# A change to a kernel

A Trainium2 kernel in Tile. Each change is traced through the code before it is run; then its result is given, and at the end why.

## The inputs

From the reference program:

~~~python
kernel_name = 'mk_conv_seq_d2_conv_nchw1024_94f0dd'
~~~

The reference program's inputs, by name, type and shape:

~~~text
x: float32 [4, 1024, 32, 32]
L0_conv_w_qkv: float32 [3072, 1024]
L0_conv_b_qkv: float32 [3072]
L0_conv_q_norm_w: float32 [1024]
L0_conv_k_norm_w: float32 [1024]
L0_conv_w_proj: float32 [1024, 1024]
L0_conv_norm_out_w: float32 [1024]
L1_conv_w1: float32 [256, 1024, 1, 1]
L1_conv_b1: float32 [256]
L1_conv_g1: float32 [256]
L1_conv_be1: float32 [256]
L1_conv_w2: float32 [256, 256, 3, 3]
L1_conv_b2: float32 [256]
L1_conv_g2: float32 [256]
L1_conv_be2: float32 [256]
L1_conv_w3: float32 [1024, 256, 1, 1]
L1_conv_b3: float32 [1024]
L1_conv_g3: float32 [1024]
L1_conv_be3: float32 [1024]
L1_conv_residual_scale: float32 [1]
~~~

## The kernel

This version passes the check below. Parts that the changes do not touch are left out, as marked.

~~~python
from collections import deque
from contextlib import ExitStack
import numpy as np
import concourse.bass as bass
import concourse.tile as tile
from concourse import mybir
from concourse.masks import make_identity
from concourse._compat import with_exitstack
F32 = mybir.dt.float32
AF = mybir.ActivationFunctionType
ALU = mybir.AluOpType
AX = mybir.AxisListType
PSUM = bass.MemoryType.PSUM
DRAM = bass.MemoryType.DRAM
P = 128
B, C, H, W = 4, 1024, 32, 32
N = H * W
NT = C // P
HD = 64
NHP = C // (2 * HD)
CH = 512
NCH = N // CH
FB = P
NFB = C // FB
PL = 256
NPT = PL // P
EPS_RMS = 1e-6
EPS_BN = 1e-5
WQ, WK, WV, WP, W1 = 0, NFB, 2 * NFB, 3 * NFB, 4 * NFB
# ... lines 30 to 34 left out
COL = {}
_at = 0
for _name, _n in _COLS:
    COL[_name] = _at
    _at += _n
NVEC = _at
SWAP = [i ^ 1 for i in range(32)]
NH = NT // 2
NG = NT // 2
QH = P // 4
SUMS = ("S2", "S1", "S3", "S4")
OUTER = ("A11", "A12", "S2", "S3", "S1", "S4", "A22")
TARGET = ("22", "11", "12", "21", "22", "12", "21")
QT = CH // 2
DEN_MIN, DEN_MAX = 1e-9, 1e15
@with_exitstack
def layers_kernel(ctx, tc, x, wblk, w2, w3, vecs, cos, sin, out):
    nc = tc.nc
    flag = ctx.enter_context(tc.tile_pool(name="flag", bufs=1))
    bad = flag.tile([1, 1], mybir.dt.int32, name="bad")
    program(tc, x, wblk, w2, w3, vecs, cos, sin, out, bad)
    shifted = nc.values_load(bad[0:1, 0:1], min_val=0, max_val=P)
    with tc.If(shifted > 0):
        program(tc, x, wblk, w2, w3, vecs, cos, sin, out, None)
@with_exitstack
def program(ctx, tc, x, wblk, w2, w3, vecs, cos, sin, out, bad):
    nc = tc.nc
    u = "f" if bad is not None else "s"
    ctx.enter_context(tc.manual_schedule(engines={mybir.EngineType.PE}))
    const = ctx.enter_context(tc.tile_pool(name=f"const{u}", bufs=1))
    dram = ctx.enter_context(tc.tile_pool(name=f"dram{u}", bufs=1, space=DRAM))
    x1d = dram.tile([NT, P, B * N], F32, name=f"x1d{u}")
    h1d = dram.tile([NPT, P, B * N], F32, name=f"h1d{u}")
    ones = const.tile([P, P], F32, name="ones")
    nc.vector.memset(ones, 1.0)
    eps_rms = const.tile([P, 1], F32, name="eps_rms")
    nc.vector.memset(eps_rms, EPS_RMS)
    eps_q = const.tile([P, 1], F32, name="eps_q")
    nc.vector.memset(eps_q, HD * EPS_RMS)
    eps_bn = const.tile([P, 1], F32, name="eps_bn")
    nc.vector.memset(eps_bn, EPS_BN)
    vec = const.tile([P, NVEC], F32, name="vec")
    nc.gpsimd.dma_start(vec, vecs)
    def col(name, i=0):
        return vec[:, COL[name] + i : COL[name] + i + 1]
    wqk = const.tile([P, NT], F32, name="wqk")
    nc.vector.tensor_tensor(
        wqk, vec[:, COL["qw"] : COL["qw"] + NT], vec[:, COL["kw"] : COL["kw"] + NT], ALU.mult
    )
    alpha = const.tile([P, 1], F32, name="alpha")
    sp = [const.tile([P, 1], F32, name=f"sp{i}") for i in range(5)]
    nc.vector.tensor_scalar(sp[0], col("rs"), -1.0, None, ALU.mult)
    nc.vector.tensor_tensor(sp[0], sp[0], col("rs"), ALU.min)
    nc.scalar.activation(sp[1], sp[0], AF.Exp)
    nc.vector.tensor_scalar(sp[2], sp[1], 1.0, None, ALU.add)
    nc.scalar.activation(sp[3], sp[2], AF.Ln)
    nc.vector.tensor_scalar(sp[2], sp[2], -1.0, None, ALU.add)
    nc.vector.tensor_scalar(sp[4], sp[2], 0.0, None, ALU.is_equal)
    nc.vector.tensor_tensor(sp[2], sp[2], sp[4], ALU.add)
    nc.vector.tensor_tensor(sp[3], sp[3], sp[4], ALU.add)
    nc.vector.reciprocal(sp[2], sp[2])
    nc.vector.tensor_tensor(sp[3], sp[3], sp[2], ALU.mult)
    nc.vector.tensor_tensor(sp[3], sp[3], sp[1], ALU.mult)
    nc.vector.tensor_scalar(alpha, col("rs"), 0.0, None, ALU.max)
    nc.vector.tensor_tensor(alpha, alpha, sp[3], ALU.add)
# ... lines 100 to 109 stand in the diff
        wring = s.enter_context(tc.tile_pool(name=f"wring{u}", bufs=8))
        tmp = s.enter_context(tc.tile_pool(name=f"tmp{u}", bufs=4))
        big = s.enter_context(tc.tile_pool(name=f"big{u}", bufs=3))
        acc = s.enter_context(tc.tile_pool(name=f"acc{u}", bufs=2))
        inner = s.enter_context(ExitStack())
        kv = inner.enter_context(tc.tile_pool(name=f"kv{u}", bufs=1))
        xp = inner.enter_context(tc.tile_pool(name=f"xp{u}", bufs=1))
        cosT = tp.tile([P, N], F32, tag="cos", name="cosT")
        sinT = tp.tile([P, N], F32, tag="sin", name="sinT")
        ident = None
        if bad is None:
# ... lines 121 to 123 left out
        half = [slice(c * CH, (c + 1) * CH) for c in range(NCH)]
        psum = {}
        open_pools = ExitStack()
        def psum_for(stage):
            open_pools.close()
            psum.clear()
            sizes = {
                "proj": [("o1", [P, CH], 4), ("o2", [P, CH], 4)],
                "att": [("sc", [P, 2, CH], 3), ("cx", [P, CH], 1), ("dn", [P, CH], 1)],
            }[stage]
            for name, shape, bufs in sizes:
                pool = open_pools.enter_context(
                    tc.tile_pool(name=f"{name}{u}{nc.next_id()}", bufs=bufs, space=PSUM, reuse_waits="tile")
# ... lines 137 to 141 left out
        def temp(name):
            return tmp.tile([P, CH], F32, tag="tmp", name=name)
        def big_temp(name):
            return big.tile([P, N], F32, tag="big", name=name)
        def load_x(b, c, rows=range(NT)):
            for i in rows:
                nc.sync.dma_start(xs[b][:, i, half[c]], x[b, i * P : (i + 1) * P, half[c]])
        def chunk(name):
            return wring.tile([P, NH, P], F32, tag="w", name=name)
        def flat(t):
            return t.rearrange("p a b -> p (a b)")
# ... lines 153 to 156 left out
        def operands(b, base, g, name):
            at = base // NT * NG + g
            if b > 0:
                out = [chunk(f"w_{name}_{o}") for o in SUMS]
                for o, t in enumerate(out):
                    nc.sync.dma_start(flat(t), wd[at, o])
                return out + [block(base, g + NG, 1, f"{name}_21")]
            a11, a12 = (block(base, g, ih, f"{name}_1{ih}") for ih in range(2))
            a21, a22 = (block(base, g + NG, ih, f"{name}_2{ih}") for ih in range(2))
            s1 = chunk(f"w_{name}_s1")
            nc.vector.tensor_tensor(s1, a21, a22, ALU.add)
            nc.vector.tensor_tensor(a21, a11, a21, ALU.subtract)
            nc.vector.tensor_tensor(a11, s1, a11, ALU.subtract)
            nc.vector.tensor_tensor(a12, a12, a11, ALU.subtract)
            spend(4 * TT)
            for o, t in enumerate((a11, s1, a21, a12)):
                nc.gpsimd.dma_start(wd[at, o], flat(t))
            return [a11, s1, a21, a12, a22]
        TT = 0.21
        later, waiting = [], deque()
        pace = {"at": 0, "room": 0.0}
        def spend(cost):
            pace["room"] -= cost
        def after(n, step):
            later.append((pace["at"] + n, step))
        def product_done(share=1.0):
            pace["at"] += share
            pace["room"] = min(pace["room"] + share, 1.2)
            due = [s for at, s in later if at <= pace["at"]]
            later[:] = [(at, s) for at, s in later if at > pace["at"]]
            for step in due:
                step()
            while waiting and pace["room"] > 0:
                next_waiting()
        def next_waiting():
# ... lines 192 to 199 stand in the diff
            b11, b12, b21, b22 = (bs[:, r, h] for r in (at, low) for h in half)
            t1, t2, t4 = (t[:, at, :] for t in ts)
            nc.vector.tensor_tensor(t1, b12, b11, ALU.subtract)
            nc.vector.tensor_tensor(t2, b22, t1, ALU.subtract)
            nc.vector.tensor_tensor(b12, b22, b12, ALU.subtract)
            nc.vector.tensor_tensor(t4, b21, t2, ALU.subtract)
        def queue_sums(ts, bs):
            for i in range(0, NH, 2):
                waiting.append((7 * TT, lambda i=i: sums(ts, bs, i)))
        def project(b, base, bs, ts, outs, bias, squares, tokens, tag, w1=None):
            right = {
                "A11": lambda i: bs[:, i, half[0]], "A12": lambda i: bs[:, i + NH, half[0]],
                "S2": lambda i: ts[1][:, i, :], "S1": lambda i: ts[0][:, i, :],
                "S3": lambda i: bs[:, i, half[1]], "S4": lambda i: bs[:, i + NH, half[1]],
                "A22": lambda i: ts[2][:, i, :],
            }
            def product(o, w, name, first, last):
                r = right[name]
                if not tokens:
                    for i in range(NH):
                        nc.tensor.matmul(
                            o, w[:, i, :], r(i), start=first and i == 0, stop=last and i == NH - 1,
# ... lines 222 to 224 left out
                for t in range(CH // P):
                    at = slice(t * P, (t + 1) * P)
                    for i in range(NH):
                        nc.tensor.matmul(
                            o[:, at], r(i)[:, at], w[:, i, :], start=first and t == 0 and i == 0,
                            stop=last and i == NH - 1, skip_group_check=True,
                        )
            def shaped(o):
                return o.rearrange("p (t f) -> p t f", f=P) if tokens else o
            def take(out, o, c):
                if bias is None or c is None:
                    nc.scalar.copy(out, shaped(o))
                else:
                    nc.scalar.activation(out, o, AF.Identity, bias=col(bias, c))
            def add(out, o, c):
                spend(TT)
                if bias is None:
                    nc.vector.tensor_tensor(out, shaped(o), out, ALU.add)
                else:
                    nc.vector.scalar_tensor_tensor(out, o, col(bias, c), out, ALU.add, ALU.add)
            def add_sbuf(out, t):
                spend(TT)
                nc.vector.tensor_tensor(out, shaped(t), out, ALU.add)
            if w1 is None:
                w1 = [block(base, g, ih, f"{tag}_{b}_{g}_{ih}") for ih in range(2) for g in range(NG)]
            w2, mine = {}, {}
            for g in range(NG):
                o = mine[g] = bank("o1", f"pa_{tag}_{b}_{g}")
                product(o, w1[g], "A11", True, False)
                take(outs(g)[0], o, None)
                product_done()
            for g in range(NG):
                c11 = outs(g)[0]
# ... lines 258 to 264 stand in the diff
            for g in range(NG):
                n = f"{tag}_{b}_{g}"
                _, c12, c21, c22 = outs(g)
                o, w = mine[g], w2[g]
                product(o, w[0], "S2", False, False)
                take(c12, o, None)
                product_done()
                o2 = bank("o2", f"pc_{n}")
                product(o2, w[1], "S1", True, False)
                p5 = temp(f"p5_{n}")
                nc.scalar.activation(p5, o2, AF.Identity, bias=col(bias, g + NG)) if bias else nc.scalar.copy(p5, o2)
                product_done()
                if g + 1 < NG:
                    w2[g + 1] = operands(b, base, g + 1, f"{tag}_{b}_{g + 1}b")
                product(o, w[2], "S3", False, False)
                take(c22, o, None)
                after(1, lambda c22=c22, p5=p5: add_sbuf(c22, p5))
                after(3, lambda c22=c22: squares(c22, 1))
                product_done()
                product(o2, w[3], "S4", False, True)
                after(1, lambda c12=c12, o2=o2, g=g: add(c12, o2, g))
                after(2, lambda c12=c12: squares(c12, 1))
                product_done()
                product(o, w[4], "A22", False, True)
                take(c21, o, g + NG)
                squares(c21, 0)
                product_done()
        def quarters(of, ob, tb, oq, tq, tokens=False):
# ... lines 293 to 331 stand in the diff
                    for i in range(2):
                        at = dict(start=first and q == 0 and i == 0, stop=last and q == 1 and i == 1)
                        if tokens:
                            nc.tensor.matmul(
                                o[:, q].rearrange("p (g f) -> p g f", g=2), r[:, i, q * P : (q + 1) * P],
                                wt[:, :, i, :], skip_group_check=True, **at,
                            )
                        else:
                            nc.tensor.matmul(o[:, q], wt[:, q, i, :], r[:, i, :], skip_group_check=True, **at)
            def b_(k, iq, tq):
                return right(k, iq, tq)
            def inner(k, part):
                t1, t2, t3, t4 = t_[k] = room(k)
                spend(2 * TT)
                if part == 0:
                    nc.vector.tensor_tensor(t1, b_(k, 0, 1), b_(k, 0, 0), ALU.subtract)
                    nc.vector.tensor_tensor(t2, b_(k, 1, 1), t1, ALU.subtract)
                else:
                    nc.vector.tensor_tensor(t3, b_(k, 1, 1), b_(k, 0, 1), ALU.subtract)
                    nc.vector.tensor_tensor(t4, b_(k, 1, 0), t2, ALU.subtract)
            def bank2(kind, name):
                return bank(kind, name).rearrange("p (q e) -> p q e", q=2)
            def target(k, oq, tq):
                ob, tb = (int(i) - 1 for i in TARGET[k])
                return quarters(dest, ob, tb, oq, tq, tokens)
            def part(k, oq, tq):
                return spare(k, oq, tq) if k > 4 else target(k, oq, tq)
            def add(out, a, b):
                spend(TT)
                nc.vector.tensor_tensor(out, a, b, ALU.add)
            def part_done(k, oq, tq):
# ... lines 363 to 367 left out
            def whole(c, h):
                ob, tb = (int(i) - 1 for i in c)
# ... lines 370 to 398 left out
            for k in range(len(OUTER)):
# ... lines 400 to 404 left out
                ob = banks_[k][2] = bank2("o2", f"p5_{n}_{k}")
                mm(ob, w[k][3], t_[k][0], True, False)
                p5 = temp(f"p5_{n}_{k}").rearrange("p (q e) -> p q e", q=2)
                nc.scalar.copy(p5, ob)
# ... lines 409 to 414 left out
                after(2 * H2, lambda k=k, p5=p5: add_to(k, 1, 1, p5))
# ... lines 416 to 419 left out
                mm(ob, w[k][5], b_(k, 1, 1), False, True)
                after(2 * H2, lambda k=k, ob=ob: add_to(k, 0, 1, ob))
                product_done(H2)
                mm(o, w[k][6], t_[k][3], False, True)
                if k > 4:
                    after(2 * H2, lambda k=k, o=o: add(target(k, 1, 0), target(k, 1, 0), o))
                else:
                    nc.scalar.copy(part(k, 1, 0), o)
                after(2 * H2, lambda k=k: outer_done(k))
                product_done(H2)
        def qk_proj(b, base, bs, ts, bias, dst, tag, w1=None, two=None):
            total = acc.tile([P, N], F32, tag="tot", name=f"sq{tag}_{b}")
# ... lines 432 to 438 stand in the diff
                    nc.scalar.activation(total[:, half[c]], at, AF.Square, bias=bias)
# ... lines 440 to 448 stand in the diff
                after(0.5, more)
            if two is None:
                project(b, base, bs, ts, outs, bias, squares, False, tag, w1)
                return total
            def ready(c):
                ob, tb = (int(i) - 1 for i in c)
                for i in range(NG):
# ... lines 456 to 469 stand in the diff
                return [
                    v[:, c * n : (c + 1) * n, f * P : (f + 1) * P] for f in (g, g + NG) for c in range(NCH)
                ]
            project(b, WV, bs, ts, outs, None, lambda *a, **k: None, True, "v")
            return v
        def operand(bs, ts):
            def right(k, iq, tq):
                name = OUTER[k]
                at = slice(2 * iq, 2 * iq + 2), slice(tq * QT, (tq + 1) * QT)
                if name in ("S2", "S1", "A22"):
                    return ts[{"S1": 0, "S2": 1, "A22": 2}[name]][:, at[0], at[1]]
                rb, tb = {"A11": (0, 0), "A12": (1, 0), "S3": (0, 1), "S4": (1, 1)}[name]
                return quarters(bs, rb, tb, iq, tq)
            return right
        def in_place(bs, ts, dest, tokens):
            right = operand(bs, ts)
            def room(k):
                e = [
                    quarters(dest, 1, 0, i, j, tokens) if k < 2 else right(0, i, j)
                    for i in range(2) for j in range(2)
                ]
                if k < 2:
                    e[3 - k] = quarters(dest, 0, 1, 1, 1 - k, tokens)
                    return e[0], e[1], e[2], e[3]
                return e[0], e[1], right(k, 0, 1), e[2 + k % 2]
            def spare(k, oq, tq):
                return right(1, k % 2, 1) if (oq, tq) == (0, 1) else right(1, oq, 0)
            return right, room, spare
        def beside(bs, ts, units):
            def room(k):
                return units[12], units[13], units[14], units[15 if k % 2 == 0 else 0]
# ... lines 501 to 507 stand in the diff
                    nc.tensor.matmul(o, ones, total[:, half[c]], start=True, stop=True)
                    nc.scalar.activation(total[:, half[c]], o, AF.Sqrt, bias=eps, scale=scale)
                after(1, invert)
            def invert():
# ... lines 512 to 547 stand in the diff
            for j in range(2):
                d = slice(j * HD, (j + 1) * HD)
                row = temp(f"row_{n}_{j}")[0:1, :]
                for t in range(CH // P):
                    sc = bank("sc", f"sm_{n}_{j}_{t}")
                    q = q_all[d, hp, c * CH + t * P : c * CH + (t + 1) * P]
                    for kh in range(N // CH):
                        nc.tensor.matmul(sc[:, kh], q, k_all[d, hp, half[kh]], start=True, stop=True)
                    m = acc.tile([P, 1], F32, tag="m", name=f"m_{n}_{j}_{t}")
                    nc.vector.tensor_reduce(m, sc.rearrange("p a k -> p (a k)"), AX.X, ALU.max, negate=True)
                    o = bank("dn", f"mt_{n}_{j}_{t}")
                    nc.tensor.matmul(o[0:1, :P], m, ident, start=True, stop=True)
                    nc.vector.tensor_copy(row[:, t * P : (t + 1) * P], o[0:1, :P])
                rows.append(row)
            return rows
        def mean_of_v(q_all, c, hp, w):
# ... lines 564 to 577 stand in the diff
                    p = probs_[:, t]
                    sc = bank("sc", f"sc_{n}_{t}")
                    for j in range(2):
                        d = slice(j * HD, (j + 1) * HD)
                        nc.tensor.matmul(
                            sc[:, j], k_all[d, hp, t * P : (t + 1) * P], q_all[d, hp, at],
                            start=True, stop=bad is not None,
                        )
                    if bad is None:
                        for j in range(2):
                            nc.tensor.matmul(sc[:, j], ones[0:1, :], rows[j], start=False, stop=True)
                    nc.scalar.activation(p, sc, AF.Exp)
                    if t == 1:
                        nc.vector.tensor_tensor(d_, probs[0], p, ALU.add)
                    elif t > 1:
                        nc.vector.tensor_tensor(d_, d_, p, ALU.add)
                    probs.append(p)
                o = bank("cx", f"cx_{n}")
                for t in range(N // P):
                    for j in range(2):
                        h0 = (2 * hp + j) * HD
                        nc.tensor.matmul(
                            o[j * HD : (j + 1) * HD, :], v[:, t, h0 : h0 + HD], probs[t][:, j],
# ... lines 601 to 611 stand in the diff
                for i, d_ in enumerate(sums_):
# ... lines 613 to 630 stand in the diff
                nc.vector.scalar_tensor_tensor(y, y, col("ow", f), total[:, at], ALU.mult, ALU.mult)
                nc.gpsimd.dma_start(y, x[b, f * P : (f + 1) * P, at], accum_op=ALU.add)
                nc.gpsimd.dma_start(x1d[f, :, b * N + at.start : b * N + at.stop], y)
            def then(c):
                if last:
# ... lines 636 to 642 stand in the diff
            o = bank("o2", f"c1_{b}_{c}_{f}")
            for i in range(NT):
                ih, ii = divmod(i, NH)
                nc.tensor.matmul(
                    o, w[f][ih][:, ii, :], ys[:, i, half[c]], start=(i == 0), stop=(i == NT - 1)
                )
                if i == NH - 1:
                    product_done()
            h = temp(f"h1_{b}_{c}_{f}")
            nc.scalar.activation(h, o, AF.Identity, bias=col("b1", f))
            def stats():
                nc.vector.bn_stats(h1stats[:, f, b * NCH + c, :], h)
                nc.sync.dma_start(h1d[f, :, b * N + c * CH : b * N + (c + 1) * CH], h)
                if then is not None:
                    then()
            after(1, stats)
            product_done()
        def norm_of(stats, g, be, name):
# ... lines 661 to 663 left out
            nc.scalar.activation(sc, mv[:, 1:2], AF.Sqrt, bias=eps_bn)
            nc.vector.reciprocal(sc, sc)
            nc.vector.tensor_tensor(sc, sc, g, ALU.mult)
            sh = st.tile([P, 1], F32, tag=f"sh{name[0]}", name=f"sh_{name}")
            nc.vector.tensor_tensor(sh, mv[:, 0:1], sc, ALU.mult)
            nc.vector.tensor_tensor(sh, be, sh, ALU.subtract)
            return sc, sh
        uw = {}
        def queue_filters():
            raw = t_tiles("w2")
            taps = w2.rearrange("p (c k f) -> p c k f", c=NPT, k=9)
            for dy in range(3):
                for dx, slot in enumerate((0, 1, 3)):
                    nc.sync.dma_start(
                        raw[dy][:, slot, :].rearrange("p (c f) -> p c f", c=NPT), taps[:, :, 3 * dy + dx, :]
                    )
            two = [tp.tile([P, 2, CH], F32, tag=n, name=f"u2_{n}") for n in ("cos", "sin")]
            def sums_of(g0, g1, g2, new):
                nc.vector.tensor_tensor(new, g0, g2, ALU.add)
                nc.scalar.mul(g1, g1, 0.5)
                nc.vector.scalar_tensor_tensor(g1, new, 0.5, g1, ALU.mult, ALU.add)
                nc.vector.tensor_tensor(new, new, g1, ALU.subtract)
            for dy in range(3):
                r = raw[dy]
                waiting.append((3 * TT, lambda r=r: sums_of(r[:, 0], r[:, 1], r[:, 3], r[:, 2])))
            for h in range(2):
                js = slice(2 * h, 2 * h + 2)
                waiting.append(
                    (6 * TT, lambda h=h, js=js: sums_of(*(raw[dy][:, js] for dy in range(3)), two[h]))
                )
# ... lines 694 to 701 stand in the diff
        def t_tiles(b):
            return [tp.tile([P, NH, CH], F32, tag=f"T{i}", name=f"t{i}_{b}") for i in range(3)]
        def v_room(name):
            return kv.tile([P, N // P, C], F32, tag="v", name=name)
        vector_and_act = {mybir.EngineType.DVE, mybir.EngineType.Activation}
        regions = ExitStack()
        regions.enter_context(tc.manual_schedule(engines=vector_and_act))
        psum_for("proj")
        xs = {0: x_tile(0)}
        ts = {0: t_tiles(0)}
        w1 = [block(WQ, 0, 0, "q_0_0_0")]
        load_x(0, 0, range(NH))
        w1 += [block(WQ, g, 0, f"q_0_{g}_0") for g in range(1, NG)]
        load_x(0, 0, range(NH, NT))
# ... lines 716 to 722 stand in the diff
            units = [flat(room[:, i // 2 : i // 2 + 1, :])[:, half[i % 2]] for i in range(16)]
            units = [t.rearrange("p (q e) -> p q e", q=2) for t in units]
            q_all = kv.tile([P, NT, N], F32, tag="q", name=f"q_{b}")
            two = (0, *beside(xs[b], ts[b], units)) if b > 0 else None
            tq = qk_proj(b, WQ, xs[b], ts[b], "bq", q_all, "q", w1 if b == 0 else None, two)
            rope(b, q_all, tq, eps_q, HD / C, None, "q", flat(room[:, 2:3, :]), b == 0)
            if b == 1:
                w = conv1_weights(b)
                for c in range(NCH):
                    for f in range(NPT):
                        conv1(b - 1, f, c, w, yt[b - 1])
            k_all = kp.tile([P, NT, N], F32, tag="k", name=f"k_{b}")
            tk = qk_proj(b, WK, xs[b], ts[b], "bk", k_all, "k")
# ... lines 736 to 783 stand in the diff
            o_norm(b, ty, yt[b], b == B - 1)
        back[B - 2] = kv.tile([P, NT, N], F32, tag="q", name="back")
        read_back(B - 2)
        w = conv1_weights("last")
        for b in (B - 3, B - 2):
            for c in range(NCH):
                for f in range(NPT):
                    conv1(b, f, c, w, back[b])
        rest()
        if bad is not None:
            dt = temp("dens")
            nc.sync.dma_start(dt, dens)
            lim = [const.tile([P, 1], F32, name=f"lim{i}") for i in range(2)]
# ... lines 797 to 800 left out
            nc.vector.tensor_tensor(lim[0], lim[0], lim[1], ALU.mult)
        inner.close()
        vp = s.enter_context(tc.tile_pool(name=f"vp{u}", bufs=1, reuse_waits="tile"))
        hx = s.enter_context(tc.tile_pool(name=f"hx{u}", bufs=3, reuse_waits="tile"))
# ... lines 805 to 814 left out
        def fill(b, i):
            nc.scalar.activation(
                pad[i][:, 1 : H + 1, 1 : W + 1], h1[b, i].rearrange("p (a c) -> p a c", a=H), AF.Relu,
                bias=n1[i][1], scale=n1[i][0],
# ... lines 819 to 862 left out
        for f in range(NPT):
            for c in range(NCH):
                then = (first_channels, other_channels)[f] if c == NCH - 1 else None
# ... lines 866 to 868 left out
        ps = s.enter_context(tc.tile_pool(name=f"ps2{u}", bufs=8, space=PSUM, reuse_waits="tile"))
# ... lines 870 to 935 left out
        for b in range(B):
# ... lines 937 to 963 left out
            if b == 0:
                for k in range(NPT):
                    for g in range(NT // NH):
                        src = w3.rearrange("p (k f) -> p k f", k=NPT)
# ... lines 968 to 989 left out
            stats = st.tile([P, B * NCH, nc.vector.BN_STATS_DIM], F32, tag="s3", name=f"s3_{f}")
# ... lines 991 to 1017 left out
def _rope_tables():
# ... lines 1019 to 1031 left out
    pair = (np.arange(P) % HD) // 2
    sign = np.where(np.arange(P) % 2 == 0, -1.0, 1.0).astype(np.float32)
    cos = np.cos(ang).astype(np.float32).T[pair]
    sin = np.sin(ang).astype(np.float32).T[pair] * sign[:, None]
# ... lines 1036 to 1039 left out
def kernel(**inputs):
# ... lines 1041 to 1047 left out
    bias = l0["b_qkv"].reshape(3, C)
# ... lines 1049 to 1054 left out
    cos, sin = _rope_tables()
# ... lines 1056 to 1068 left out
    for name, v in given.items():
        v = np.ascontiguousarray(v)
        arrays[f"in_{name}_dram"] = v
        args.append(nc.dram_tensor(f"in_{name}_dram", v.shape, mybir.dt.from_np(v.dtype), kind="ExternalInput").ap())
    args.append(nc.dram_tensor("out_0_dram", (B, C, N), F32, kind="ExternalOutput").ap())
# ... lines 1074 to 1077 left out
~~~

## The check

Each version is built for the chip and then run in the instruction-level simulator with its race detector on. The run must end, and the outputs must be finite and agree with the reference within bounds. A version can fail by a data race, a semaphore race, a deadlock, NaN or inf, wrong values, a read of memory that it has not written, or a refusal by the build. The simulator fills memory that was never written with NaN and refuses most reads of bytes that still belong to an earlier tile. Tile gives a tile its slot at its first write; tiles of one tag take their slots in the order in which the code first writes them, while other ready work may be reordered; a deadlock over slots is found when the kernel is built.

## Change 1, to the kernel above

~~~diff
--- before.py
+++ after.py
@@ -100,10 +100,8 @@
     h2stats = const.tile([P, NPT, B * NCH, nc.vector.BN_STATS_DIM], F32, name="h2stats")
     h1stats = const.tile([P, NPT, B * NCH, nc.vector.BN_STATS_DIM], F32, name="h1stats")
     wd = dram.tile([4 * NG, len(SUMS), P, NH * P], F32, name=f"wd{u}")
-    wd2 = dram.tile([3, len(OUTER), 7, P, CH], F32, name=f"wd2{u}")
+    wd2 = dram.tile([3, len(OUTER), len(SUMS), P, CH], F32, name=f"wd2{u}")
     dens = dram.tile([P, CH], F32, name=f"dens{u}")
-    bq_swapped = const.tile([P, NT], F32, name="bq_swapped")
-    nc.vector.stream_shuffle(bq_swapped, vec[:, COL["bq"] : COL["bq"] + NT], SWAP)
     with tc.tile_pool(name=f"st{u}", bufs=2) as st, ExitStack() as s:
         tp = s.enter_context(tc.tile_pool(name=f"tp{u}", bufs=1))
         kp = s.enter_context(tc.tile_pool(name=f"kp{u}", bufs=1))
@@ -192,8 +190,8 @@
             cost, step = waiting.popleft()
             spend(cost)
             step()
-        def rest(leave=0):
-            while later or len(waiting) > leave:
+        def rest():
+            while later or waiting:
                 product_done()
         def sums(ts, bs, i):
             at, low = slice(i, i + 2), slice(i + NH, i + NH + 2)
@@ -258,7 +256,7 @@
                 o2 = bank("o2", f"pb_{tag}_{b}_{g}")
                 product(o2, w1[NG + g], "A12", True, True)
                 after(1, lambda o2=o2, c11=c11, g=g: add(c11, o2, g))
-                after(2, lambda c11=c11: squares(c11, 0, early=True))
+                after(2, lambda c11=c11: squares(c11, 0))
                 product_done()
                 if g == 1:
                     w2[0] = operands(b, base, 0, f"{tag}_{b}_0b")
@@ -293,39 +291,41 @@
             if tokens:
                 return of[:, 4 * tb + 2 * tq : 4 * tb + 2 * tq + 2, ob * CH + oq * QT : ob * CH + (oq + 1) * QT]
             return of[:, 4 * ob + 2 * oq : 4 * ob + 2 * oq + 2, tb * CH + tq * QT : tb * CH + (tq + 1) * QT]
-        def prepare(which, base, k, g, alloc):
+        def quarter(t, base, k, oq, iq):
             ob, ih = {"A11": (0, 0), "A12": (0, 1), "A22": (1, 1)}.get(OUTER[k], (None, None))
-            pair = alloc(f"pre_{which}_{k}_{g}")
-            for i, t in enumerate(pair):
-                gg = g + 2 * i
-                if ob is None:
-                    nc.sync.dma_start(t, wd[base // NT * NG + gg, SUMS.index(OUTER[k])])
-                else:
-                    nc.sync.dma_start(t, wblk[base + ob * NG + gg][:, ih * CH : (ih + 1) * CH])
+            if ob is None:
+                at = base // NT * NG + 2 * oq
+                src = wd[at : at + 2, SUMS.index(OUTER[k]), :, iq * QT : (iq + 1) * QT]
+            else:
+                at = base + ob * NG + 2 * oq
+                src = wblk[at : at + 2][:, :, ih * CH + iq * QT : ih * CH + (iq + 1) * QT]
+            nc.sync.dma_start(t.rearrange("p (g f) -> p g f", g=2), src.rearrange("g p f -> p g f"))
+        def prepare(which, base, k, alloc):
+            a11, a12, a21, a22 = a = alloc(f"pre_{which}_{k}")
+            for i, t in enumerate(a):
+                quarter(t, base, k, i // 2, i % 2)
             def make():
-                new = alloc(f"new_{which}_{k}_{g}")
-                s2, s1, s3, s4 = (n[:, h * QT : (h + 1) * QT] for n in new for h in range(2))
-                a11, a12, a21, a22 = (a[:, h * QT : (h + 1) * QT] for a in pair for h in range(2))
-                nc.vector.tensor_tensor(s1, a21, a22, ALU.add)
-                nc.vector.tensor_tensor(s2, s1, a11, ALU.subtract)
-                nc.vector.tensor_tensor(s3, a11, a21, ALU.subtract)
-                nc.vector.tensor_tensor(s4, a12, s2, ALU.subtract)
-                at = slice(g * QT, (g + 1) * QT)
-                for m, a in enumerate((a11, a12, s2, s1, s3, s4, a22)):
-                    nc.sync.dma_start(wd2[which, k, m][:, at], a)
+                nc.vector.tensor_tensor(a22, a21, a22, ALU.add)
+                nc.vector.tensor_tensor(a21, a11, a21, ALU.subtract)
+                nc.vector.tensor_tensor(a11, a22, a11, ALU.subtract)
+                nc.vector.tensor_tensor(a12, a12, a11, ALU.subtract)
+                for m, t in enumerate((a11, a22, a21, a12)):
+                    nc.gpsimd.dma_start(wd2[which, k, m], t)
             return make
         def pieces(name):
-            return [flat(chunk(f"w_{name}_{i}")) for i in range(2)]
+            return [flat(chunk(f"w_{name}_{i}")) for i in range(4)]
         def big_pieces(name):
-            t = big_temp(name)
-            return [t[:, h] for h in half]
-        def project2(b, which, right, room, spare, dest, tokens, tag, ready):
+            return [t[:, h] for t in (big_temp(f"{name}_{i}") for i in range(2)) for h in half]
+        def project2(b, which, base, right, room, spare, dest, tokens, tag, ready):
             n, H2 = f"{tag}_{b}", 0.5
             w, banks_, t_ = {}, {}, {}
             def weights(k):
                 w[k] = [chunk(f"w_{n}_{k}_{m}") for m in range(7)]
-                for m in range(7):
-                    nc.sync.dma_start(flat(w[k][m]), wd2[which, k, m])
+                for m, t in enumerate(w[k]):
+                    if m in (0, 1, 6):
+                        quarter(flat(t), base, k, m // 6, m and 1)
+                    else:
+                        nc.sync.dma_start(flat(t), wd2[which, k, m - 2])
             def mm(o, wt, r, first, last):
                 wt = flat(wt).rearrange("p (g i f) -> p g i f", g=2, i=2)
                 for q in range(2):
@@ -432,7 +432,7 @@
             seen = set()
             def outs(g):
                 return [dst[:, f, h] for f in (g, g + NG) for h in half]
-            def squares(at, c, early=False, bias=None):
+            def squares(at, c, bias=None):
                 bias = 0.0 if bias is None else bias
                 if c not in seen:
                     seen.add(c)
@@ -440,9 +440,6 @@
                     return
                 sq = temp(f"sq_{tag}_{b}")
                 nc.scalar.activation(sq, at, AF.Square, bias=bias)
-                if early:
-                    nc.gpsimd.dma_start(total[:, half[c]], sq, accum_op=ALU.add)
-                    return
                 def more():
                     spend(TT)
                     nc.vector.tensor_tensor(total[:, half[c]], total[:, half[c]], sq, ALU.add)
@@ -456,14 +453,14 @@
                     f = ob * NG + i
                     after(
                         0.5 * (i // 2 + 1),
-                        lambda f=f: squares(dst[:, f, half[tb]], tb, c == "11", col(bias, f) if bias else None),
+                        lambda f=f: squares(dst[:, f, half[tb]], tb, col(bias, f) if bias else None),
                     )
-            project2(b, two[0], two[1], two[2], two[3], dst, False, tag, ready)
+            project2(b, two[0], base, two[1], two[2], two[3], dst, False, tag, ready)
             return total
         def v_proj(b, bs, ts, two=None):
             v = kv.tile([P, N // P, C], F32, tag="v", name=f"v_{b}")
             if two is not None:
-                project2(b, 1, two(v)[0], two(v)[1], two(v)[2], v, True, "v", lambda c: None)
+                project2(b, 1, WV, two(v)[0], two(v)[1], two(v)[2], v, True, "v", lambda c: None)
                 return v
             def outs(g):
                 n = N // P // 2
@@ -501,7 +498,7 @@
             def spare(k, oq, tq):
                 return units[1 + k % 2] if (oq, tq) == (0, 1) else units[3 + oq]
             return operand(bs, ts), room, spare
-        def inverse_rms(total, eps, scale, name, then):
+        def inverse_rms(total, eps, scale, name, then, lag=4):
             def root():
                 for c in range(NCH):
                     o = bank("o2", f"ss_{name}_{c}")
@@ -512,36 +509,28 @@
                 for c in range(NCH):
                     waiting.append((5 * TT, lambda c=c: nc.vector.reciprocal(total[:, half[c]], total[:, half[c]])))
                     then(c)
-            after(4, root)
+            after(lag, root)
         def rope(b, dst, total, eps, scale, w, tag, rc, biased=True):
-            swapped = {}
             def tables():
                 nc.vector.tensor_tensor(rc, cosT, total, ALU.mult)
                 nc.vector.tensor_tensor(total, sinT, total, ALU.mult)
-            def swap(f):
-                sw = swapped[f] = big_temp(f"{tag}s_{b}_{f}")
+            def turn(f):
+                k, other = dst[:, f, :], big_temp(f"{tag}s_{b}_{f}")
+                for t, table in ((other, total), (k, rc)):
+                    if w is not None:
+                        nc.vector.scalar_tensor_tensor(t, k, w[:, f : f + 1], table, ALU.mult, ALU.mult)
+                    elif biased:
+                        nc.vector.tensor_tensor(t, k, table, ALU.mult)
+                    else:
+                        nc.vector.scalar_tensor_tensor(t, k, col("bq", f), table, ALU.add, ALU.mult)
                 for i in range(2):
-                    nc.gpsimd.dma_start(sw[i::2, :], dst[1 - i :: 2, f, :])
-            def turn(f):
-                if f + 2 < NT:
-                    swap(f + 2)
-                k, sw = dst[:, f, :], swapped.pop(f)
-                for t, table, bias in ((k, rc, col("bq", f)), (sw, total, bq_swapped[:, f : f + 1])):
-                    if w is not None:
-                        nc.vector.scalar_tensor_tensor(t, t, w[:, f : f + 1], table, ALU.mult, ALU.mult)
-                    elif biased:
-                        nc.vector.tensor_tensor(t, t, table, ALU.mult)
-                    else:
-                        nc.vector.scalar_tensor_tensor(t, t, bias, table, ALU.add, ALU.mult)
-                nc.vector.tensor_tensor(k, k, sw, ALU.add)
+                    nc.gpsimd.dma_start(dst[i::2, f, :], other[1 - i :: 2, :], accum_op=ALU.add)
             def then(c):
                 if c == 0:
-                    for f in range(2):
-                        swap(f)
                     return
                 waiting.append((4 * TT, tables))
                 for f in range(NT):
-                    waiting.append((6 * TT, lambda f=f: turn(f)))
+                    waiting.append((4 * TT, lambda f=f: turn(f)))
             inverse_rms(total, eps, scale, f"{tag}_{b}", then)
         def shifts(q_all, k_all, n, hp, c):
             rows = []
@@ -564,14 +553,14 @@
             cx = q_all[:, hp, half[c]]
             nc.vector.tensor_tensor(cx, cx, w, ALU.mult)
             nc.gpsimd.tensor_scalar(cx, cx, col("bv", hp), None, ALU.add)
-        def attention(b, c, q_all, k_all, v, probs_, ready, extra):
+        def attention(b, c, q_all, k_all, v, probs_, late, ready, extra):
             at = half[c]
             sums_ = []
             for hp in range(NHP):
                 n = f"{b}_{c}_{hp}"
-                if waiting:
-                    next_waiting()
                 rows = shifts(q_all, k_all, n, hp, c) if bad is None else None
+                if late:
+                    late.pop(0)()
                 probs = []
                 d_ = acc.tile([P, 2, CH], F32, tag="tot", name=f"den_{n}")
                 for t in range(N // P):
@@ -601,11 +590,13 @@
                             start=(t == 0), stop=(t == N // P - 1),
                         )
                 nc.scalar.copy(q_all[:, hp, at], o)
+                sums_.append(d_)
+                if hp % 2 == 1:
+                    for r in ready:
+                        mean_of_v(q_all, *r)
+                    ready.clear()
                 if extra:
                     extra.pop(0)()
-                sums_.append(d_)
-                if ready:
-                    mean_of_v(q_all, *ready.pop(0))
                 if hp % 2 == 0:
                     continue
                 dn = bank("dn", f"dn_{n}")
@@ -613,18 +604,20 @@
                     for j in range(2):
                         q = slice((2 * i + j) * QH, (2 * i + j + 1) * QH)
                         nc.tensor.matmul(dn[q, :], ones[:, :QH], d_[:, j], start=True, stop=True)
-                r = temp(f"rec_{n}")
-                nc.vector.reciprocal(r, dn)
-                k = 2 * ((b * NCH + c) * NHP + hp - 1)
-                if bad is not None:
-                    nc.sync.dma_start(dens[k : k + 4, :], r[::QH, :])
-                w = big_temp(f"inv_{n}")
-                for i in range(2):
-                    for j in range(4):
-                        q = slice((2 * i + j // 2) * QH, (2 * i + j // 2 + 1) * QH)
-                        nc.sync.dma_start(w[j * QH : (j + 1) * QH, half[i]], r[q, :])
-                    ready.append((c, hp - 1 + i, w[:, half[i]]))
                 sums_ = []
+                late.append(lambda *a, n=n, hp=hp, dn=dn: inverses(b, c, hp, n, dn, ready))
+        def inverses(b, c, hp, n, dn, ready):
+            r = temp(f"rec_{n}")
+            nc.vector.reciprocal(r, dn)
+            k = 2 * ((b * NCH + c) * NHP + hp - 1)
+            if bad is not None:
+                nc.sync.dma_start(dens[k : k + 4, :], r[::QH, :])
+            w = big_temp(f"inv_{n}")
+            for i in range(2):
+                for j in range(4):
+                    q = slice((2 * i + j // 2) * QH, (2 * i + j // 2 + 1) * QH)
+                    nc.sync.dma_start(w[j * QH : (j + 1) * QH, half[i]], r[q, :])
+                ready.append((c, hp - 1 + i, w[:, half[i]]))
         def o_norm(b, total, ys, last):
             def norm(f, at):
                 y = ys[:, f, at]
@@ -636,7 +629,7 @@
                     waiting.extend([(TT, lambda f=f: norm(f, half[c])) for f in range(NT)])
                 elif c == 1:
                     waiting.extend([(2 * TT, lambda f=f: norm(f, slice(0, N))) for f in range(NT)])
-            inverse_rms(total, eps_rms, 1.0 / C, f"y_{b}", then)
+            inverse_rms(total, eps_rms, 1.0 / C, f"y_{b}", then, 5 if last else 4)
         def conv1_weights(name):
             return [[block(W1, f, ih, f"c1_{name}_{f}_{ih}") for ih in range(2)] for f in range(NPT)]
         def conv1(b, f, c, w, ys, then=None):
@@ -694,8 +687,8 @@
             for i in range(4):
                 for j in range(4):
                     uw[i, j] = two[j // 2][:, j % 2] if i == 2 else raw[(0, 1, None, 2)[i]][:, j]
-        def read_back(b):
-            for i in range(NT):
+        def read_back(b, rows=range(NT)):
+            for i in rows:
                 nc.sync.dma_start(back[b][:, i, :], x1d[i, :, b * N : (b + 1) * N])
         def x_tile(b):
             return xp.tile([P, NT, N], F32, tag="x", name=f"x_{b}")
@@ -716,7 +709,8 @@
         w1 += [block(WQ, g, 1, f"q_0_{g}_1") for g in range(NG)]
         load_x(0, 1)
         nc.sync.dma_start(cosT, cos)
-        nc.sync.dma_start(sinT, sin)
+        for i in range(2):
+            nc.sync.dma_start(sinT[i::2, :], sin[1 - i :: 2, :])
         queue_sums(ts[0], xs[0])
         room = v_room("rq_0")
         for b in range(B):
@@ -736,48 +730,58 @@
             rk = acc.tile([P, N], F32, tag="tot", name=f"rk_{b}")
             rope(b, k_all, tk, eps_rms, 1.0 / C, wqk, "k", rk)
             v = v_proj(b, xs[b], ts[b], (lambda v, b=b: in_place(xs[b], ts[b], v, True)) if b > 0 else None)
-            rest(leave=4)
-            regions.close()
+            rest()
             psum_for("att")
-            extra = []
+            todo = []
             if b < 2:
                 which, base = ((0, WQ), (2, WP))[b]
-                def prepare_all(k, g, which=which, base=base):
-                    prepare(which, base, k, g, pieces)()
-                extra = [lambda k=k, g=g: prepare_all(k, g) for k in range(len(OUTER)) for g in range(2)]
-            ready = []
+                todo = [(which, base, k) for k in range(len(OUTER))]
+            if b == 0:
+                todo += [(1, WV, k) for k in range(3)]
+            made = []
+            def extra_step():
+                if made:
+                    made.pop()()
+                if todo:
+                    made.append(prepare(*todo.pop(0), pieces))
+            extra = [extra_step] * (len(todo) + 1) if todo else []
+            late, ready = [], []
             probs_ = xp.tile([P, N // P, 2, CH], F32, tag="x", name=f"p_{b}")
             for c in range(NCH):
-                attention(b, c, q_all, k_all, v, probs_, ready, extra)
-            for r in ready:
-                mean_of_v(q_all, *r)
+                attention(b, c, q_all, k_all, v, probs_, late, ready, extra)
             psum_for("proj")
-            regions.enter_context(tc.manual_schedule(engines=vector_and_act))
             room = v_room(f"to_{b}")
             tc_ = [
                 room[:, 2 * i : 2 * i + 2, :].rearrange("p a (c t) -> p (a c) t", c=NCH) for i in range(3)
             ]
-            if b > 0:
-                for i in range(0, NH, 2):
-                    after(1 + i, lambda i=i: sums(tc_, q_all, i))
-            else:
-                queue_sums(tc_, q_all)
+            def means(q_all=q_all, ready=ready):
+                for r in ready:
+                    mean_of_v(q_all, *r)
+            after(0.1, late.pop(0))
+            after(1, lambda q=q_all, t=tc_: sums(t, q, 0))
+            after(3, means)
+            after(4, lambda q=q_all, t=tc_: sums(t, q, 2))
             if b + 1 < B:
                 xs[b + 1] = x_tile(b + 1)
                 ts[b + 1] = t_tiles(b + 1)
-                for c in range(NCH):
-                    load_x(b + 1, c)
-                queue_sums(ts[b + 1], xs[b + 1])
+                rows = (0, 1, 4, 5, 2, 3, 6, 7)
+                for j in range(NT):
+                    def load(b=b, i=rows[j]):
+                        for c in range(NCH):
+                            load_x(b + 1, c, (i,))
+                    after(3 + 1.5 * j, load)
+                for i in range(0, NH, 2):
+                    def queue(b=b, i=i):
+                        waiting.append((7 * TT, lambda: sums(ts[b + 1], xs[b + 1], i)))
+                    after(3 + 1.5 * (2 * i + 3) + 2, queue)
                 if b == 0:
-                    for k in range(len(OUTER)):
-                        for g in range(2):
-                            def step(k=k, g=g):
-                                after(2, prepare(1, WV, k, g, big_pieces))
-                            waiting.append((5 * TT, step))
+                    for k in range(3, len(OUTER)):
+                        after(5 * (k - 3) + 0.5, lambda k=k: after(4, prepare(1, WV, k, big_pieces)))
             else:
-                queue_filters()
                 back = {B - 3: x_tile(b + 1)}
-                read_back(B - 3)
+                after(3, queue_filters)
+                for i in range(NT):
+                    after(8 + 1.5 * i, lambda i=i: read_back(B - 3, (i,)))
             yt[b] = kp.tile([P, NT, N], F32, tag="k", name=f"y_{b}")
             two = (2, *in_place(q_all, tc_, yt[b], False)) if b > 0 else None
             ty = qk_proj(b, WP, q_all, tc_, None, yt[b], "y", None, two)
~~~

### Trace

1. Hunks in order.
- `wd2` goes from 7 to 4 operands per `k`; `bq_swapped` is removed.
- `rest` loses `leave`; `squares` loses `early` and its accumulating DMA into `total`.
- New `quarter` loads from `wd` or `wblk`; `prepare` takes four pieces (tag `w` or `big`) and sums in place; `weights` loads `m` 0, 1, 6 through `quarter`.
- `inverse_rms` gains `lag`.
- `rope`: no swapped copy; `other` (tag `big`) is added into `dst` by partition-strided accumulating DMA.
- `attention`: the reciprocal of `dn` moves to `inverses`, run through `late`.
- `o_norm` lag 5 when last; `read_back` by rows; `sinT` loaded with partition pairs swapped.
- Main loop: `regions.close()` and the re-entry are removed; `extra_step`; the last `late` step, `means`, `sums`, x loads, filters and `read_back` are deferred with `after`.

2. Are the `wd2` indices consistent? In `make`: `a22 = a21 + a22` is s1; `a21 = a11 - a21` is s3, with `a11` still original; `a11 = s1 - a11` is s2; `a12 = a12 - s2` is s4. The store order `(a11, a22, a21, a12)` is s2, s1, s3, s4. The old slots 2 to 5 held s2, s1, s3, s4, and `wd2[which, k, m - 2]` matches them. `quarter(..., m // 6, m and 1)` gives (0,0), (0,1), (1,1) for m = 0, 1, 6, that is a11, a12, a22. The layout `p (g f)` with block `at + g`, `at` including `2 * oq`, equals the old `gg = g + 2 * i` stored at column `g * QT`. The operands are unchanged.

3. Is every `wd2` entry written before batch 1? For b = 0 `todo` holds 7 + 3 = 10 items, `extra` 11 steps, and attention offers 2 × 8 = 16 calls. Step 1 loads item 0, step 11 makes item 9. V items 3 to 6 start at 0.5, 5.5, 10.5, 15.5 and are made 4 later. One item holds 4 of the 8 `w` slots, or 2 of the 3 `big` slots. For b = 1 eight steps cover seven items. `wd` for WV is written by `operands` in `v_proj` of b = 0, before attention.

4. Does the new rotation equal the old? Old: `k[p]·rc[p] + k[p^1]·sin[p]·inv`. New: `other[p] = k[p]·sinT[p]·inv` with `sinT[p] = sin[p^1]`, and `dst[i::2] += other[1 - i :: 2]`, giving `k[p^1]·sin[p]·inv`. The loop writes `other` before scaling `k` in place. The bias `col("bq", f)` at partition p^1 replaces `bq_swapped` correctly. Accumulate is issued from `nc.gpsimd`, which the Trainium skill, "DMA: Bandwidth & Descriptors", names as the only issuer for it. For K, the old sine term carried `w[p]`; the new one carries `w[p^1]`, because `w[:, f : f + 1]` is applied before the swap and `wqk` is not swapped. Unless `wqk` is equal within each pair, K is wrong. That is a value fault, seen only if the run happens.

5. Ring `dn` in the fast program (`bad` set). The `att` stage takes `sc` 3 × 2 banks, `cx` 1 and `dn` 1: all 8 banks, so `dn` has exactly one slot. At hp = 1 four matmuls write `dn_n`. At hp = 2 `late.pop(0)()` runs `nc.vector.reciprocal(r, dn)` and frees it. At hp = 3 `ready` holds hp 0 and 1, both are normalised, then the next `dn` is written. The `dn` of c = 0, hp = 7 is read at c = 1, hp = 0, and its means run at hp = 1. In this program the reader always precedes the next writer.

6. Ring `dn` in the fallback program (`bad is None`), which is built inside `tc.If` as well. The order at the top of the trip is:
`rows = shifts(q_all, k_all, n, hp, c) if bad is None else None`, then `if late: late.pop(0)()`.
`shifts` contains `o = bank("dn", f"mt_{n}_{j}_{t}")`, `nc.tensor.matmul(o[0:1, :P], m, ident, ...)` and `nc.vector.tensor_copy(row[:, ...], o[0:1, :P])`.
Trips hp = 0 and 1: `late` is empty and each `mt` tile is freed by its copy. The end of hp = 1 writes `dn_0_0_1` into the only slot and leaves it unread. Trip hp = 2: the first `mt` matmul needs that slot. The slot is freed only by the reciprocal in `inverses`, which the code issues after all eight `mt` copies.

7. Can the reciprocal be moved ahead? Before the change `regions.close()` ended `manual_schedule(engines=vector_and_act)` ahead of attention, and the reciprocal directly followed the `dn` matmuls anyway. Now the region entered by `regions.enter_context(tc.manual_schedule(engines=vector_and_act))` before the first projection stays open, so VectorE keeps written order. The Trainium skill, "PSUM — Partial Sum Buffer", states that the VectorE queue is strict FIFO. The cycle: `tensor_copy(row, o)` waits on the `mt` matmul; that matmul waits for the `dn` slot; the slot waits for `reciprocal(r, dn)`; the reciprocal stands behind the copy on VectorE. The body of `bank` is left out, but the bank count of step 5 leaves no second slot. This is a slot deadlock at b = 0, c = 0, hp = 2 of the fallback program, independent of data.

8. The last `dn` of each batch. `psum_for("proj")` runs `open_pools.close()`, and `after(0.1, late.pop(0))` issues `reciprocal(r, dn)` only at the first `product_done` of the output projection. So `dn` is read after its pool has closed, while its bank already belongs to the eight `proj` banks. How the builder treats such a read is not printed, and the Trainium skill does not say. A refusal here would come while the fast program is traced, earlier than step 7; it remains a possibility that the lines cannot settle.

9. Deferred `sums` and `means`. `sums(t, q, 0)` at 1 touches rows 0, 1, 4, 5 in both halves; hp 4 and 5 of c = 1 were normalised at hp = 7. `means` at 3 handles rows 6 and 7 of half 1, filled into `ready` at 0.1, and `sums(t, q, 2)` at 4 follows it. The A11 and A12 products of b = 0 read half 0 only, finished at c = 1, hp = 1. For b > 0 the early lines of the `project2` loop are left out.

10. Deferred x loads. Rows 0, 1, 4, 5 load at 3, 4.5, 6, 7.5 and `queue` for i = 0 fires at 9.5; rows 2, 3, 6, 7 finish at 13.5 and i = 2 fires at 3 + 10.5 + 2 = 15.5. Each sum reads rows already loaded. `read_back` ends at 18.5, inside a projection of 28 products or 24.5 half-step units.

11. Weighing. Three faults stand. The unswapped `wqk` of step 4 needs a run to show. The read after pool closure in step 8 depends on unseen builder behaviour. The cycle of steps 6 and 7 follows from printed lines, holds on every schedule under the fixed VectorE order, and is found when the kernel is built, before any value is compared. The forecast is a deadlock over the single `dn` slot, with a build refusal as the second candidate.

Verdict before the run: it deadlocks (chance of passing: 5 in 100).

### Result

The version deadlocked.

~~~text
DeadlockException: Deadlock detected!
Tile x_1_17453 (needed by I-17518, InstDMACopy from kernel.py::146) is waiting for a slot of tag 'x' of pool 'xps' (bufs=1); all of that tag's slots are held by p_0_14895.
Tile w_pre_0_3_0_15524 (needed by I-15528, InstDMACopy from kernel.py::302) is waiting for a slot of tag 'w' of pool 'wrings' (bufs=8); all of that tag's slots are held by w_pre_0_1_0_15192, w_pre_0_1_1_15193, w_pre_0_1_2_15194, w_pre_0_1_3_15195, w_pre_0_2_0_15364, w_pre_0_2_1_15365, w_pre_0_2_2_15366, w_pre_0_2_3_15367.
Tile mt_0_0_2_0_0_15211 (needed by I-15212, InstMatmult from kernel.py::548) is waiting for a slot of tag 'dn' of pool 'dns14891' (bufs=1); all of that tag's slots are held by dn_0_0_1_15200.
If the tiles on a line above must be live at the same time, raise bufs= for their tag or give some of them another tag.
  line 1078, in kernel: with tile.TileContext(nc) as tc:
~~~

## Trying a fix

Steps 6 and 7 found this fault: `mt_0_0_2_0_0_15211`, needed by I-15212 at line 548, waits on `dns14891` (bufs=1), held by `dn_0_0_1_15200`. The `x` and `w` lines wait downstream. `late` must run before `shifts`; another bank is unavailable, because `att` already fills all eight.

~~~diff
--- before.py
+++ after.py
@@ -559,7 +559,7 @@
             for hp in range(NHP):
                 n = f"{b}_{c}_{hp}"
-                rows = shifts(q_all, k_all, n, hp, c) if bad is None else None
                 if late:
                     late.pop(0)()
+                rows = shifts(q_all, k_all, n, hp, c) if bad is None else None
                 probs = []
                 d_ = acc.tile([P, 2, CH], F32, tag="tot", name=f"den_{n}")
~~~

The reciprocal now precedes the first `mt` matmul in written order, so each `dn` tile is read before its slot is asked for again. The fast program keeps its order, since `shifts` does not run there. The `tmp` tag holds two rows and one `rec`, within four slots. Left over are the unswapped `wqk` of step 4, harmless only if its values agree within pairs, and the last `dn` read after `open_pools.close()`. Chance of passing: 80 in 100.

The patched version passed the check.

The run confirms that `late.pop(0)()` before `shifts` cures the slot cycle; the patched version was not run on a chip. "`late` must run before `shifts`" is too strong: `mt` tiles could likely use tag `cx`. The fallback gives up deferring the reciprocal behind `shifts`; the fast program keeps its order. No result shows whether the `tc.If` branch ran. "Harmless only if its values agree within pairs" goes further than the printed lines: where paired values of `wqk` differ, the new K differs from the old K, but the reference that would say which is right is not printed.

## Why change 1 failed

The rule comes from the code and the message: a one-slot tag passes to the next tile only after the holder's last read. Tile's order of first writes also fixes the cycle. `row` and `r` both come from `temp`, tag `tmp`, and the copy in `shifts` is the first write of `row`, so the reciprocal cannot pass it. Before the change the reciprocal directly followed the `dn` matmuls in the code, ahead of the next trip's `shifts`.

On a chip. The build stops while the instructions are being ordered, so no program exists and nothing reaches a chip.

The trace in hindsight. Steps 5 to 7 decided it, down to the trip and the single slot. Step 11's count of three standing faults is one too many: the read after pool closure is no fault for the build, since the patched version keeps `after(0.1, late.pop(0))` and passes. That settles step 8's doubt.

Step 7 rested on the left-out body of `bank` and on a reading of `manual_schedule`; the message confirms the single slot, and the order of first writes in tag `tmp` holds the reciprocal back without that reading. Step 9 left the early `project2` lines open.

Step 4 shows that the new K differs from the old K where `wqk` differs within a pair; its "K is wrong" takes the old form as the right one, which no printed line shows. A norm weight applied before the rotation would travel with its own channel, as in the new form. So step 11's "fault" for `wqk` is not established either, and the condition stays open. The patched version keeps the unswapped `wqk` and its outputs agree within bounds, so this check's inputs do not expose it. That does not show the rotation right for weights that differ within a pair.

To carry over. When a change defers the last reader of a tile in a `bufs=1` tag, list every other allocation of that tag, including those in a branch such as `bad is None`, and check that neither engine order, nor the order of first writes, nor data makes the reader wait for the next tile's first write or its consumers. Issuing the reader ahead of them in the code is the simple way to ensure this.
